# A change to a kernel

A Trainium2 kernel in raw Bass. Each change is traced through the code before it is run; then its result is given, and at the end why.

## The inputs

From the reference program:

~~~python
kernel_name = 'mk_cond_resid_d4_seqx_r4_03d825'
~~~

The reference program's inputs, by name, type and shape:

~~~text
x: float32 [64, 64, 512]
itok_B_1_198: int32 [64]
itok_B_0_7: int32 [64]
itok_B_0_6: int32 [64]
itok_B_0_3: int32 [64]
L0_cond_weights: float32 [200, 64, 64]
L1_cond_weights: float32 [8, 64, 64]
L2_cond_W: float32 [512, 512]
L2_cond_A: float32 [8, 16, 512]
L2_cond_Bm: float32 [8, 512, 16]
L2_cond_scalings: float32 [8]
L3_cond_W_base: float32 [512, 512]
L3_cond_Wt: float32 [512, 512]
L3_cond_A: float32 [4, 16, 512]
L3_cond_B_w: float32 [4, 512, 16]
L3_cond_Wp: float32 [512, 512]
L3_cond_scaling: float32 [4]
~~~

## The kernel

This version passes the check below.

~~~python
from contextlib import ExitStack
import concourse.bass as bass
from concourse import mybir
F32 = mybir.dt.float32
F32R = mybir.dt.float32r
I32 = mybir.dt.int32
ALU = mybir.AluOpType
ACT = mybir.ActivationFunctionType
ET = mybir.EngineType
NP = 32
KC = 4
NX = 4
NS = 4
NTA = 4
NV = 8
NM = 4
NY = 4
NO = 3
NU = 2
WARM = 5
QB = 4
NQ = NP // QB
VL = 4
CL_POOL = (0, 3)
A3T, B2T, B3T, A2T = 0, 256, 768, 1024
WA_COLS = 1536
ID, MB, MK, SC2, SC3, I2 = 0, 128, 130, 134, 135, 136
CC_COLS = 200
VROWS = 576
RG = 4
def build(nc, xT, wa, cc, w2, wbt, wt, wpt, w0t, w1, ivec, ireg, out):
    vd = nc.dram_tensor("v_table", (2 * VROWS, 512), F32).ap()
    vdh, vdl = vd[0:VROWS], vd[VROWS:2 * VROWS]
    with ExitStack() as ctx:
        def sb(name, shape, dt=F32):
            return ctx.enter_context(nc.sbuf_tensor(name, shape, dt))
        def sem(name):
            return ctx.enter_context(nc.semaphore(name))
        X = sb("X", [128, NX, 2, KC, 128])
        XS = sb("XS", [128, NS, KC, 256], F32R)
        FH = sb("FH", [128, KC, 512], F32R)
        FL = sb("FL", [128, KC, 512], F32R)
        TA2 = sb("TA2", [128, 8, 8, 16], F32R)
        TE = sb("TE", [128, 4, 8, 16], F32R)
        TAP = sb("TAP", [128, NTA, 8, 64], F32R)
        VP = sb("VP", [128, NV, 512], F32R)
        G3S = VP[:, :, :].rearrange("p (k h) n -> p k h n", h=2)
        BD0 = sb("BD0", [128, 2 * QB, 128])
        BD1 = sb("BD1", [128, 2 * QB, 128])
        W1I = sb("W1I", [128, 8, 64])
        MS = sb("MS", [128, NM, 2, 128], F32R)
        YS = sb("YS", [128, NY, 2, 512], F32R)
        W2S = YS
        OUT = sb("OUT", [128, NO, 2, 512])
        WPT = OUT[:, 0:2, :, :].rearrange("p a b n -> p (a b) n")
        B2S = sb("B2S", [128, KC, 2, 128], F32R)
        B3S = sb("B3S", [128, KC, 2, 64], F32R)
        A3S = sb("A3S", [128, KC, 2, 64], F32R)
        CU = sb("CU", [128, NU, 256])
        DU = sb("DU", [128, NU, 256])
        UU = sb("UU", [128, NU, 128])
        US = sb("US", [128, NU, 2, 128], F32R)
        WA = sb("WA", [128, WA_COLS])
        CC = sb("CC", [128, CC_COLS])
        W2 = sb("W2", [128, KC, 512])
        G3 = sb("G3", [128, KC, 512])
        WT = sb("WT", [128, KC, 512])
        T = WT
        W1R = sb("W1R", [128, 8, 64])
        PT = sb("PT", [128, KC, 2, 64])
        PTS = sb("PTS", [128, KC, 2, 64], F32R)
        HB = sb("HB", [128, 128], F32R)
        BPM = sb("BPM", [128, 4, 128], F32R)
        T3 = sb("T3", [128, 2, 512])
        BC = T3[:, 0, :]
        V3T = sb("V3T", [128, 2, 512], F32R)
        V2U = sb("V2U", [128, 512])
        PST = V2U
        WPS = sb("WPS", [128, KC, 2, 512], F32R)
        VTS = WPS
        IV = sb("IV", [128, 65], I32)
        IX = sb("IX", [128, 32], I32)
        IR = sb("IR", [1, 256], I32)
        bank = {n: ctx.enter_context(nc.psum_tensor(n, [128, 512], F32))
                for n in ("Y0", "Y1", "Y2", "Z0", "Z1", "U0", "U1", "M")}
        FB = [bank[n] for n in ("Y0", "Y1", "Z0", "Z1")]
        V2B, PB, V3B, BPB, PSB = bank["Y2"], bank["U0"], bank["U1"], bank["M"], bank["M"]
        CB = [bank[n] for n in ("U0", "U1", "M", "Y2")]
        BASEB, BTB = bank["U0"], bank["U1"]
        LASTB = [bank[f"Y{(NP - 3) % 3}"], bank[f"Y{(NP - 2) % 3}"]]
        def yb(i):
            return bank[f"Y{i % 3}"]
        def zb(i):
            return bank[f"Z{i % 2}"]
        def ub(i):
            return bank[f"U{i % 2}"]
        def f32(ap):
            return ap.bitcast(F32)
        def wa_k(at, n, k):
            return WA[:, at + n * k:at + n * (k + 1)]
        def ta2(h):
            return TA2[:, :, :, :].rearrange("p a (k h) r -> p h k a r", h=2)[:, h]
        def te(h):
            return TE[:, :, :, :].rearrange("p e (k h) r -> p h k e r", h=2)[:, h]
        def columns(h):
            return slice(256 * h, 256 * h + 256)
        sc2, sc3 = CC[:, SC2:SC2 + 1], CC[:, SC3:SC3 + 1]
        a2v = WA[:, A2T:A2T + 512].rearrange("p (k a r) -> p k a r", k=KC, a=8)
        b2v = WA[:, B2T:B2T + 512].rearrange("p (k n) -> p k n", k=KC)
        a3v = WA[:, A3T:A3T + 256].rearrange("p (k n) -> p k n", k=KC)
        b3v = WA[:, B3T:B3T + 256].rearrange("p (k n) -> p k n", k=KC)
        ptb = PB[:, 0:256].rearrange("p (k n) -> p k n", k=KC)
        btb = BTB[:, 0:256].rearrange("p (k e r) -> p k e r", k=KC, e=4)
        dma_ir, dma_iv, dma_cc, dma_wa, dma_a2t, dma_w1, dma_vt = (
            sem(f"dma_{n}") for n in ("ir", "iv", "cc", "wa", "a2t", "w1", "vt"))
        dma_w2 = [sem(f"dma_w2_{k}") for k in range(KC)]
        dma_wbt = [sem(f"dma_wbt_{k}") for k in range(KC)]
        dma_wt = [sem(f"dma_wt_{k}") for k in range(KC)]
        dma_wpt = [sem(f"dma_wpt_{k}") for k in range(KC)]
        dma_x = [sem(f"dma_x{s}") for s in range(NX)]
        dma_out = [sem(f"dma_out{s}") for s in range(NO)]
        dma_v = [sem(f"dma_v{s}") for s in range(NV)]
        dma_bd = [sem(f"dma_bd{s}") for s in range(2)]
        pe_warm, pe_ps, pe_p, pe_v3, pe_bp, pe_v2, pe_c, pe_base, pe_f, pe_bt = (
            sem(f"pe_{n}") for n in ("warm", "ps", "p", "v3", "bp", "v2", "c", "base", "f", "bt"))
        pe_m, pe_lr1, pe_main, pe_lr2, pe_left, pe_last = (
            sem(f"pe_{n}") for n in ("m", "lr1", "main", "lr2", "left", "last"))
        act_w2h, act_g3h, act_b2h, act_b3h, act_a3h, act_wth, act_pst, act_wph, act_pt, act_v3x, act_bph, act_v3h = (
            sem(f"act_{n}") for n in ("w2h", "g3h", "b2h", "b3h", "a3h", "wth", "pst", "wph", "pt", "v3x", "bph", "v3h"))
        act_a2h, act_v2u, act_ch, act_bc, act_fh, act_bth = (
            sem(f"act_{n}") for n in ("a2h", "v2u", "ch", "bc", "fh", "bth"))
        act_xh, act_mh, act_cu, act_uh, act_yh, act_out, act_last = (
            sem(f"act_{n}") for n in ("xh", "mh", "cu", "uh", "yh", "out", "last"))
        dve_zero, dve_g2, dve_g3, dve_g3h, dve_w2l, dve_g3l, dve_b2l, dve_b3l, dve_ix = (
            sem(f"dve_{n}") for n in ("zero", "g2", "g3", "g3h", "w2l", "g3l", "b2l", "b3l", "ix"))
        dve_wpl, dve_ptl, dve_v3a, dve_bpl, dve_bpm, dve_v3l, dve_a2l, dve_t, dve_cl = (
            sem(f"dve_{n}") for n in ("wpl", "ptl", "v3a", "bpl", "bpm", "v3l", "a2l", "t", "cl"))
        dve_fl, dve_btl, dve_w1i, dve_a3l, dve_wtl = (sem(f"dve_{n}") for n in ("fl", "btl", "w1i", "a3l", "wtl"))
        dve_xl, dve_tap, dve_ml, dve_du, dve_uu, dve_ul, dve_yl, dve_out = (
            sem(f"dve_{n}") for n in ("xl", "tap", "ml", "du", "uu", "ul", "yl", "out"))
        pool_zero, pool_cl, pool_bd = (sem(f"pool_{n}") for n in ("zero", "cl", "bd"))
        def wait_cl(eng, e):
            if e in CL_POOL:
                eng.wait_ge(pool_cl, CL_POOL.index(e) + 1)
            else:
                eng.wait_ge(dve_cl, e + 1 - sum(j < e for j in CL_POOL))
        def wait_out_slot(eng, g):
            if g >= NO:
                eng.wait_ge(dma_out[g % NO], 16 * (g // NO))
        I0R, I1R, IAR, IER = 0, 64, 128, 192
        def table_rows(eng_t, off, count, most):
            return nc.values_load_multi_w_load_instructions(
                IR[0:1, off:off + count], engines=[eng_t], min_val=0, max_val=most,
                skip_runtime_bounds_check_because="rows of the adapter tables, by the reference")[1]
        block = ctx.enter_context(nc.Block())
        @block.sync
        def _(sp):
            def load_x(g):
                if g >= NX:
                    sp.wait_ge(dve_xl, 2 * (g - NX) + 2)
                sp.dma_start(X[:, g % NX, :, :, :], xT[g]).then_inc(dma_x[g % NX], 16)
            def load_w2(k):
                sp.dma_start(W2[:, k, :], w2[:, k, :]).then_inc(dma_w2[k], 16)
            def load_g3(k):
                sp.dma_start(G3[:, k, :], wbt[:, k, :]).then_inc(dma_wbt[k], 16)
            sp.dma_start(CC[:, :], cc).then_inc(dma_cc, 16)
            load_w2(0)
            load_w2(1)
            load_g3(1)
            sp.dma_start(WA[:, 0:A2T], wa[:, 0:A2T]).then_inc(dma_wa, 16)
            for k in range(KC):
                sp.dma_start(WT[:, k, :], wt[:, k, :]).then_inc(dma_wt[k], 16)
            for k in range(KC):
                sp.dma_start(WPT[:, k, :], wpt[:, k, :]).then_inc(dma_wpt[k], 16)
            rows = {}
            def load_rows(q):
                a = table_rows(ET.SP, I0R + 2 * QB * q, 2 * QB, 199)
                b = table_rows(ET.SP, I1R + 2 * QB * q, 2 * QB, 7)
                for j in range(2 * QB):
                    rows[2 * QB * q + j] = (a[j], b[j])
            def load_w0(i):
                if i >= 2 * QB:
                    sp.wait_ge(pe_m, i - 2 * QB + 1)
                for b in range(2):
                    h = slice(64 * b, 64 * b + 64)
                    sp.dma_start(BD0[h, i % (2 * QB), h],
                                 w0t[bass.DynSlice(rows[2 * i + b][0], 1), :, :].rearrange("o r n -> (o r) n")
                                 ).then_inc(dma_bd[(i // QB) % 2], 16)
            def load_w1(i):
                for b in range(2):
                    h = slice(64 * b, 64 * b + 64)
                    sp.dma_start(BD1[h, i % (2 * QB), h],
                                 W1I[h, bass.DynSlice(rows[2 * i + b][1], 1), :].rearrange("p o n -> p (o n)")
                                 ).then_inc(dma_bd[(i // QB) % 2], 16)
            for k in range(2, KC):
                load_g3(k)
                load_w2(k)
            for h in range(2):
                sp.dma_start(W1R[64 * h:64 * h + 64, :, :], w1).then_inc(dma_w1, 16)
            load_x(0)
            sp.dma_start(WA[:, A2T:WA_COLS], wa[:, A2T:WA_COLS]).then_inc(dma_a2t, 16)
            load_x(1)
            sp.wait_ge(dma_ir, 16)
            sp.wait_ge(pool_zero, 1)
            load_rows(0)
            for i in range(QB):
                load_w0(i)
            sp.wait_ge(dve_w1i, 1)
            for i in range(QB):
                load_w1(i)
            sp.wait_ge(dve_v3l, 1)
            sp.dma_start(vd.rearrange("(h r) n -> r h n", h=2)[512:576], f32(V3T[0:64, :, :])).then_inc(dma_vt, 16)
            for e in range(4):
                sp.wait_ge(act_ch, e + 1)
                sp.dma_start(vdh[128 * e:128 * e + 128], f32(VTS[:, e, 0, :])).then_inc(dma_vt, 16)
            for e in (0, 1, 2, 3):
                wait_cl(sp, e)
                sp.dma_start(vdl[128 * e:128 * e + 128], f32(VTS[:, e, 1, :])).then_inc(dma_vt, 16)
            for g in range(2, NX):
                load_x(g)
            load_rows(1)
            for i in range(QB, 2 * QB):
                load_w0(i)
                load_w1(i)
            for g in range(NP // 2 - 2):
                if g + NX < NP // 2:
                    load_x(g + NX)
                if g + QB < NP // 2:
                    if g % 2 == 0:
                        load_rows(g // 2 + 2)
                    for i in (2 * g + 2 * QB, 2 * g + 2 * QB + 1):
                        load_w0(i)
                        load_w1(i)
                sp.wait_ge(act_out, 2 * g + 2)
                sp.dma_start(out[256 * g:256 * g + 256, :].rearrange("(j p) n -> p j n", p=128),
                             OUT[:, g % NO, :, :]).then_inc(dma_out[g % NO], 16)
            for i in range(NP - 4, NP - 2):
                sp.wait_ge(act_out, i + 1)
                sp.dma_start(out[128 * i:128 * i + 128, :], OUT[:, (i // 2) % NO, i % 2, :]
                             ).then_inc(dma_out[(i // 2) % NO], 16)
            i, slot = NP - 2, (NP // 2 - 1) % NO
            sp.wait_ge(dve_out, 1)
            sp.dma_start(out[128 * i:128 * i + 128, :], OUT[:, slot, 0, :]).then_inc(dma_out[slot], 16)
            i = NP - 1
            sp.wait_ge(act_last, 1)
            sp.dma_start(out[128 * i:128 * i + 128, columns(0)], OUT[:, slot, 1, columns(0)]
                         ).then_inc(dma_out[slot], 16)
            for s in range(NO):
                parts = [2 if g == NP // 2 - 2 else 3 if g == NP // 2 - 1 else 1 for g in range(s, NP // 2, NO)]
                sp.wait_ge(dma_out[s], 16 * sum(parts))
        @block.tensor
        def _(pe):
            pe.wait_ge(dve_zero, 1)
            z = UU[:, :, :].rearrange("p a n -> p (a n)")
            for n in range(WARM):
                pe.matmul(V2B[:, 0:256], UU[:, 0, :], z, start=True, stop=True)
            pe.matmul(V2B[:, 0:128], UU[:, 0, :], z[:, 0:128], start=True, stop=True).then_inc(pe_warm, 1)
            def f_terms(k, l, r, c):
                return pe.matmul(FB[c][:, :], W2S[:, k, l, 128 * c:128 * c + 128], G3S[:, k, r, :],
                                 start=(k + l + r == 0), stop=(k == KC - 1 and r == 1))
            def f_high(k):
                if k == 0:
                    pe.wait_ge(dve_g3h, 1)
                else:
                    pe.wait_ge(act_g3h, k)
                    pe.wait_ge(act_w2h, k + 2)
                for c in (1, 2, 3, 0):
                    if k == 0 and c < 2:
                        pe.wait_ge(act_w2h, 2 - c)
                    f_terms(k, 0, 0, c)
            def f_low2(k):
                pe.wait_ge(dve_w2l, k + 1)
                for c in range(KC):
                    f_terms(k, 1, 0, c)
            def f_low3(k):
                pe.wait_ge(dve_g3l, k + 1)
                for c in range(KC):
                    f_terms(k, 0, 1, c)
            def v2(k):
                pe.wait_ge(dve_g3l, k + 1)
                for l, r in ((0, 0), (0, 1), (1, 0)):
                    last = pe.matmul(V2B[:, :], B2S[:, k, l, :], G3S[:, k, r, :],
                                     start=(k + l + r == 0), stop=(k == KC - 1 and l == 1))
                return last
            f_high(0)
            f_low3(0)
            f_low2(0)
            f_high(1)
            f_low2(1)
            f_low3(1)
            pe.wait_ge(dve_b2l, 1)
            pe.wait_ge(pe_warm, 1)
            v2(0)
            v2(1)
            pe.wait_ge(dve_a3l, 1)
            for k in range(KC):
                pe.wait_ge(dve_wtl, k + 1)
                for r, half in enumerate((FH, FL)):
                    last = pe.matmul(PSB[:, :], A3S[:, k, :, :].rearrange("p h n -> p (h n)"), half[:, k, :],
                                     start=(k + r == 0), stop=(k + r == KC))
            last.then_inc(pe_ps, 1)
            pe.wait_ge(dve_b3l, 1)
            for k in range(KC):
                pe.wait_ge(dve_wpl, k + 1)
                for r in range(2):
                    last = pe.matmul(V3B[:, :], B3S[:, k, :, :].rearrange("p h n -> p (h n)"), WPS[:, k, r, :],
                                     start=(k + r == 0), stop=(k + r == KC))
            last.then_inc(pe_v3, 1)
            pe.wait_ge(act_pst, 1)
            pe.wait_ge(dma_cc, 16)
            for c in range(KC):
                last = pe.matmul(ptb[:, c, :], PST[:, 128 * c:128 * c + 128], CC[:, I2:I2 + 64],
                                 start=True, stop=True)
            last.then_inc(pe_p, 1)
            f_high(2)
            f_low2(2)
            f_low3(2)
            pe.wait_ge(act_pt, 2)
            pe.wait_ge(dma_wa, 16)
            for k in range(KC):
                last = pe.matmul(BPB[:, 0:128], PT[:, k, :, :].rearrange("p o n -> p (o n)"), wa_k(B2T, 128, k),
                                 start=(k == 0), stop=(k == KC - 1))
            last.then_inc(pe_bp, 1)
            v2(2)
            v2(3).then_inc(pe_v2, 1)
            pe.wait_ge(dve_bpm, 1)
            pe.wait_ge(dve_v3l, 1)
            for e in range(4):
                if e == 3:
                    pe.wait_ge(act_v2u, 1)
                pe.matmul(CB[e][:, :], BPM[:, e, :], V3T[:, 0, :], start=True, stop=False)
                pe.matmul(CB[e][:, :], BPM[:, e, :], V3T[:, 1, :], start=False, stop=True).then_inc(pe_c, 1)
            pe.wait_ge(dve_ptl, 1)
            pe.wait_ge(dve_w2l, KC)
            pe.wait_ge(dve_t, 1)
            for k in range(KC):
                for r in range(2):
                    last = pe.matmul(BASEB[:, :], PTS[:, k, :, :].rearrange("p h n -> p (h n)"), W2S[:, k, r, :],
                                     start=(k + r == 0), stop=(k + r == KC))
            last.then_inc(pe_base, 1)
            for c in range(KC):
                f_terms(KC - 1, 0, 0, c)
                f_terms(KC - 1, 1, 0, c)
                f_terms(KC - 1, 0, 1, c).then_inc(pe_f, 1)
            pe.wait_ge(act_bc, 1)
            pe.wait_ge(dve_t, 2)
            for c in range(KC):
                last = pe.matmul(BTB[:, 64 * c:64 * c + 64], BC[:, 128 * c:128 * c + 128], CC[:, I2:I2 + 64],
                                 start=True, stop=True)
            last.then_inc(pe_bt, 1)
            def main(i):
                pe.wait_ge(dve_xl, i + 1)
                if i == 2:
                    pe.wait_ge(dve_t, 4)
                elif i >= 3:
                    pe.wait_ge(dve_yl, i - 2)
                for k in range(KC):
                    if i == 0:
                        pe.wait_ge(dve_fl, k + 1)
                    hi, lo = XS[:, i % NS, k, 0:128], XS[:, i % NS, k, 128:256]
                    pe.matmul(yb(i)[:, :], hi, FH[:, k, :], start=(k == 0), stop=False)
                    pe.matmul(yb(i)[:, :], hi, FL[:, k, :], start=False, stop=False)
                    last = pe.matmul(yb(i)[:, :], lo, FH[:, k, :], start=False, stop=False)
                last.then_inc(pe_main, 1)
            def m(j):
                pe.wait_ge(pool_bd, 2 * j // QB + 1)
                if j == 0:
                    pe.wait_ge(dve_t, 3)
                else:
                    pe.wait_ge(dve_ml, j)
                for b in range(2):
                    s = (2 * j + b) % (2 * QB)
                    pe.matmul(bank["M"][:, 128 * b:128 * b + 128], BD0[:, s, :], BD1[:, s, :],
                              start=True, stop=True).then_inc(pe_m, 1)
            def lr1(i):
                pe.wait_ge(dve_xl, i + 1)
                pe.wait_ge(dve_tap, i + 1)
                if i >= 2:
                    pe.wait_ge(dve_du, i - 1)
                for k in range(KC):
                    last = pe.matmul(ub(i)[:, 0:256],
                                     TAP[:, i % NTA, 2 * k:2 * k + 2, :].rearrange("p h n -> p (h n)"),
                                     XS[:, i % NS, k, :], start=(k == 0), stop=(k == KC - 1))
                last.then_inc(pe_lr1, 1)
            def lr2(i):
                pe.wait_ge(dve_ul, i + 1)
                pe.wait_ge(dma_v[i % NV], 16 * (i // NV + 1))
                pe.matmul(yb(i)[:, :], US[:, i % NU, 0, :], VP[:, i % NV, :], start=False, stop=False)
                pe.matmul(yb(i)[:, :], US[:, i % NU, 1, :], VP[:, i % NV, :], start=False, stop=True
                          ).then_inc(pe_lr2, 1)
            def left_terms(o, i, c):
                mh, ml = MS[:, i % NM, 0, :], MS[:, i % NM, 1, :]
                pe.matmul(o, mh, YS[:, i % NY, 0, c], start=True, stop=False)
                pe.matmul(o, mh, YS[:, i % NY, 1, c], start=False, stop=False)
                return pe.matmul(o, ml, YS[:, i % NY, 0, c], start=False, stop=True)
            def left(i):
                pe.wait_ge(dve_yl, i + 1)
                pe.wait_ge(dve_ml, i // 2 + 1)
                if i >= 2:
                    pe.wait_ge(act_out, i - 1)
                left_terms(zb(i)[:, :], i, slice(0, 512)).then_inc(pe_left, 1)
            main(0)
            m(0)
            main(1)
            lr1(0)
            lr1(1)
            main(2)
            lr2(0)
            lr1(2)
            lr2(1)
            lr1(3)
            m(1)
            for i in range(3, NP - 1):
                main(i)
                lr2(i - 1)
                lr1(i + 1)
                if i % 2 and i > 3:
                    m(i // 2)
                left(i - 3)
            lr2(NP - 2)
            m(NP // 2 - 1)
            left(NP - 4)
            main(NP - 1)
            lr2(NP - 1)
            left(NP - 3)
            left(NP - 2)
            pe.wait_ge(dve_yl, NP)
            for h in range(2):
                left_terms(LASTB[h][:, 0:256], NP - 1, columns(h)).then_inc(pe_last, 1)
        @block.scalar
        def _(act):
            def copy(out_, in_):
                return act.activation(out_, in_, ACT.Copy)
            def xh(i):
                g = i // 2
                act.wait_ge(dma_x[g % NX], 16 * (g // NX + 1))
                if i >= NS:
                    act.wait_ge(pe_main, i - NS + 1)
                    act.wait_ge(pe_lr1, i - NS + 1)
                copy(XS[:, i % NS, :, 0:128], X[:, g % NX, i % 2, :, :]).then_inc(act_xh, 1)
            def cu(i):
                act.wait_ge(pe_lr1, i + 1)
                if i >= NU:
                    act.wait_ge(dve_du, i - NU + 1)
                copy(CU[0:64, i % NU, :], ub(i)[64:128, 0:256])
                copy(CU[64:128, i % NU, :], ub(i)[0:64, 0:256]).then_inc(act_cu, 1)
            def uh(i):
                act.wait_ge(dve_uu, i + 1)
                if i >= NU:
                    act.wait_ge(pe_lr2, i - NU + 1)
                for b in range(2):
                    c = slice(64 * b, 64 * b + 64)
                    last = act.activation(US[:, i % NU, 0, c], UU[:, i % NU, c], ACT.Copy,
                                          scale=CC[:, MB + b:MB + b + 1])
                last.then_inc(act_uh, 1)
            def mh(j):
                act.wait_ge(pe_m, 2 * j + 2)
                if 2 * j >= NM:
                    act.wait_ge(pe_left, 2 * j - NM + 2)
                s = 2 * j % NM
                copy(MS[:, s:s + 2, 0, :], bank["M"][:, 0:256].rearrange("p (b n) -> p b n", b=2)).then_inc(act_mh, 1)
            def yh(i):
                act.wait_ge(pe_lr2, i + 1)
                if i >= NY:
                    act.wait_ge(pe_left, i - NY + 1)
                copy(YS[:, i % NY, 0, :], yb(i)[:, :]).then_inc(act_yh, 1)
            def out_copy(i):
                act.wait_ge(pe_left, i + 1)
                wait_out_slot(act, i // 2)
                copy(OUT[:, (i // 2) % NO, i % 2, :], zb(i)[:, :]).then_inc(act_out, 1)
            def w2h(k):
                act.wait_ge(dve_g2, k + 1)
                copy(W2S[:, k, 0, :], W2[:, k, :]).then_inc(act_w2h, 1)
            def g3h(k):
                act.wait_ge(dve_g3, k + 1)
                copy(G3S[:, k, 0, :], G3[:, k, :]).then_inc(act_g3h, 1)
            def ch(e):
                act.wait_ge(dve_t, e + 1)
                copy(VTS[:, e, 0, :], T[:, e, :]).then_inc(act_ch, 1)
            def fh(c):
                act.wait_ge(pe_f, c + 1)
                copy(FH[:, c, :], FB[c][:, :]).then_inc(act_fh, 1)
            act.dma_start(G3[:, 0, :], wbt[:, 0, :]).then_inc(dma_wbt[0], 16)
            act.wait_ge(dma_w2[0], 16)
            copy(W2S[:, 0, 0, 128:512], W2[:, 0, 128:512]).then_inc(act_w2h, 1)
            act.wait_ge(dve_g2, 1)
            copy(W2S[:, 0, 0, 0:128], W2[:, 0, 0:128]).then_inc(act_w2h, 1)
            w2h(1)
            g3h(1)
            act.wait_ge(dma_wa, 16)
            copy(B2S[:, :, 0, :], b2v).then_inc(act_b2h, 1)
            copy(A3S[:, :, 0, :], a3v).then_inc(act_a3h, 1)
            copy(B3S[:, :, 0, :], b3v).then_inc(act_b3h, 1)
            for k in range(KC):
                act.wait_ge(dma_wt[k], 16)
                copy(FH[:, k, :], WT[:, k, :]).then_inc(act_wth, 1)
            for k in range(KC):
                act.wait_ge(dma_wpt[k], 16)
                copy(WPS[:, k, 0, :], WPT[:, k, :]).then_inc(act_wph, 1)
            act.wait_ge(pe_ps, 1)
            copy(PST[:, :], PSB[:, :]).then_inc(act_pst, 1)
            g3h(2)
            w2h(2)
            act.wait_ge(pe_v3, 1)
            copy(T3[0:64, 0, :], V3B[64:128, :])
            copy(T3[64:128, 0, :], V3B[0:64, :]).then_inc(act_v3x, 1)
            act.wait_ge(pe_p, 1)
            copy(PTS[:, :, 0, :], ptb).then_inc(act_pt, 1)
            copy(PT[:, :, :, :], ptb.rearrange("p k (o n) -> p k o n", o=1).broadcast_to([128, KC, 2, 64])
                 ).then_inc(act_pt, 1)
            g3h(3)
            act.wait_ge(dma_cc, 16)
            act.wait_ge(dve_v3a, 1)
            act.activation(V3T[:, 0, :], T3[:, 1, :], ACT.Copy, scale=sc3).then_inc(act_v3h, 1)
            w2h(3)
            act.wait_ge(pe_bp, 1)
            copy(HB[:, :], BPB[:, 0:128]).then_inc(act_bph, 1)
            act.wait_ge(dma_a2t, 16)
            copy(ta2(0), a2v).then_inc(act_a2h, 1)
            act.wait_ge(pe_v2, 1)
            act.activation(V2U[:, :], V2B[:, :], ACT.Copy, scale=sc2).then_inc(act_v2u, 1)
            xh(0)
            ch(0)
            ch(1)
            ch(2)
            ch(3)
            act.wait_ge(pe_base, 1)
            copy(BC[:, :], BASEB[:, :]).then_inc(act_bc, 1)
            for c in range(KC):
                fh(c)
            act.wait_ge(pe_bt, 1)
            copy(te(0), btb).then_inc(act_bth, 1)
            xh(1)
            mh(0)
            xh(2)
            cu(0)
            cu(1)
            uh(0)
            uh(1)
            xh(3)
            yh(0)
            xh(4)
            yh(1)
            cu(2)
            xh(5)
            uh(2)
            for i in range(3, NP):
                cu(i)
                if i % 2 == 0:
                    mh(i // 2 - 1)
                if i > 3:
                    out_copy(i - 4)
                uh(i)
                if i + 3 < NP:
                    xh(i + 3)
                yh(i - 1)
            mh(NP // 2 - 1)
            out_copy(NP - 4)
            yh(NP - 1)
            out_copy(NP - 3)
            slot = (NP // 2 - 1) % NO
            act.wait_ge(pe_last, 1)
            wait_out_slot(act, NP // 2 - 1)
            copy(OUT[:, slot, 1, columns(0)], LASTB[0][:, 0:256]).then_inc(act_last, 1)
            act.wait_ge(dve_out, 2)
            act.dma_start(out[128 * (NP - 1):128 * NP, columns(1)], OUT[:, slot, 1, columns(1)]
                          ).then_inc(dma_out[slot], 16)
        @block.vector
        def _(dve):
            rows = {}
            def load_rows(g):
                a = table_rows(ET.DVE, IAR + 2 * RG * g, 2 * RG, 7)
                e = table_rows(ET.DVE, IER + 2 * RG * g, 2 * RG, 3)
                for b in range(2 * RG):
                    rows[2 * RG * g + b] = (a[b], e[b])
            def minus(dst, src, high):
                return dve.tensor_tensor(dst, src, f32(high), ALU.subtract)
            def xl(i):
                dve.wait_ge(act_xh, i + 1)
                minus(XS[:, i % NS, :, 128:256], X[:, (i // 2) % NX, i % 2, :, :],
                      XS[:, i % NS, :, 0:128]).then_inc(dve_xl, 1)
            def tap(i):
                if i >= NTA:
                    dve.wait_ge(pe_lr1, i - NTA + 1)
                if i == 0:
                    dve.wait_ge(dve_btl, 1)
                    dve.wait_ge(dve_a2l, 1)
                for b in range(2):
                    a, e = rows[2 * i + b]
                    c = 32 * b
                    dve.tensor_copy(TAP[:, i % NTA, :, c:c + 16],
                                    TA2[:, bass.DynSlice(a, 1), :, :].rearrange("p o k r -> p (o k) r"))
                    last = dve.tensor_copy(TAP[:, i % NTA, :, c + 16:c + 32],
                                           TE[:, bass.DynSlice(e, 1), :, :].rearrange("p o k r -> p (o k) r"))
                last.then_inc(dve_tap, 1)
            def du(i):
                dve.wait_ge(act_cu, i + 1)
                if i >= NU:
                    dve.wait_ge(dve_uu, i - NU + 1)
                dve.tensor_tensor(DU[:, i % NU, :], ub(i)[:, 0:256], CU[:, i % NU, :], ALU.add).then_inc(dve_du, 1)
            def uu(i):
                dve.wait_ge(dve_du, i + 1)
                if i == 0:
                    dve.wait_ge(pe_warm, 1)
                if i >= NU:
                    dve.wait_ge(act_uh, i - NU + 1)
                    dve.wait_ge(dve_ul, i - NU + 1)
                d = DU[:, i % NU, :]
                dve.tensor_tensor(UU[:, i % NU, :], d[:, 0:128], d[:, 128:256], ALU.add).then_inc(dve_uu, 1)
            def ul(i):
                dve.wait_ge(act_uh, i + 1)
                for b in range(2):
                    c = slice(64 * b, 64 * b + 64)
                    last = dve.scalar_tensor_tensor(out=US[:, i % NU, 1, c], in0=UU[:, i % NU, c],
                                                    scalar=CC[:, MB + b:MB + b + 1],
                                                    in1=f32(US[:, i % NU, 0, c]), op0=ALU.mult, op1=ALU.subtract)
                last.then_inc(dve_ul, 1)
            def ml(j):
                dve.wait_ge(act_mh, j + 1)
                s = 2 * j % NM
                minus(MS[:, s:s + 2, 1, :], bank["M"][:, 0:256].rearrange("p (b n) -> p b n", b=2),
                      MS[:, s:s + 2, 0, :]).then_inc(dve_ml, 1)
            def yl(i):
                dve.wait_ge(act_yh, i + 1)
                minus(YS[:, i % NY, 1, :], yb(i)[:, :], YS[:, i % NY, 0, :]).then_inc(dve_yl, 1)
            def g2(k):
                d = W2[:, k, 128 * k:128 * k + 128]
                dve.wait_ge(dma_w2[k], 16)
                dve.tensor_tensor(d, d, CC[:, ID:ID + 128], ALU.add).then_inc(dve_g2, 1)
            def g3(k):
                d = G3[:, k, 128 * k:128 * k + 128]
                dve.wait_ge(dma_wbt[k], 16)
                dve.tensor_tensor(d, d, CC[:, ID:ID + 128], ALU.add).then_inc(dve_g3, 1)
            def w2l(k):
                dve.wait_ge(act_w2h, k + 2)
                minus(W2S[:, k, 1, :], W2[:, k, :], W2S[:, k, 0, :]).then_inc(dve_w2l, 1)
            def g3l(k):
                if k == 0:
                    dve.wait_ge(dve_g3h, 1)
                else:
                    dve.wait_ge(act_g3h, k)
                minus(G3S[:, k, 1, :], G3[:, k, :], G3S[:, k, 0, :]).then_inc(dve_g3l, 1)
            def t(e):
                dve.wait_ge(pe_c, e + 1)
                if e == 0:
                    dve.wait_ge(act_v2u, 1)
                dve.scalar_tensor_tensor(out=T[:, e, :], in0=CB[e][:, :], scalar=sc2, in1=V2U[:, :],
                                         op0=ALU.mult, op1=ALU.add).then_inc(dve_t, 1)
            def cl(e):
                dve.wait_ge(act_ch, e + 1)
                minus(VTS[:, e, 1, :], T[:, e, :], VTS[:, e, 0, :]).then_inc(dve_cl, 1)
            def fl(c):
                dve.wait_ge(act_fh, c + 1)
                minus(FL[:, c, :], FB[c][:, :], FH[:, c, :]).then_inc(dve_fl, 1)
            dve.memset(UU[:, :, :], 0.0).then_inc(dve_zero, 1)
            dve.wait_ge(dma_cc, 16)
            g3(0)
            dve.wait_ge(dve_g3, 1)
            dve.tensor_copy(G3S[:, 0, 0, :], G3[:, 0, :]).then_inc(dve_g3h, 1)
            g2(0)
            g3l(0)
            w2l(0)
            g2(1)
            g3(1)
            w2l(1)
            g3l(1)
            dve.wait_ge(act_b2h, 1)
            minus(B2S[:, :, 1, :], b2v, B2S[:, :, 0, :]).then_inc(dve_b2l, 1)
            dve.wait_ge(act_a3h, 1)
            minus(A3S[:, :, 1, :], a3v, A3S[:, :, 0, :]).then_inc(dve_a3l, 1)
            dve.wait_ge(act_b3h, 1)
            minus(B3S[:, :, 1, :], b3v, B3S[:, :, 0, :]).then_inc(dve_b3l, 1)
            dve.wait_ge(dma_iv, 16)
            dve.tensor_scalar(IX[:, :], IV[:, 0:32], 16.0, None, ALU.mult)
            dve.tensor_scalar(IV[:, 32:64], IV[:, 32:64], 128.0, None, ALU.mult).then_inc(dve_ix, 1)
            dve.wait_ge(dve_ix, 1)
            dve.tensor_tensor(IX[:, :], IX[:, :], IV[:, 32:64], ALU.add).then_inc(dve_ix, 1)
            dve.wait_ge(dve_ix, 2)
            dve.tensor_tensor(IX[:, :], IX[:, :], IV[:, 64:65].broadcast_to([128, 32]), ALU.add
                              ).then_inc(dve_ix, 1)
            for k in range(KC):
                dve.wait_ge(act_wth, k + 1)
                minus(FL[:, k, :], WT[:, k, :], FH[:, k, :]).then_inc(dve_wtl, 1)
            for k in range(KC):
                dve.wait_ge(act_wph, k + 1)
                minus(WPS[:, k, 1, :], WPT[:, k, :], WPS[:, k, 0, :]).then_inc(dve_wpl, 1)
            g3(2)
            g2(2)
            g3(3)
            g3l(2)
            w2l(2)
            g2(3)
            dve.wait_ge(dma_w1, 32)
            dve.tensor_tensor(W1I[:, :, :], W1R[:, :, :],
                              CC[:, I2:I2 + 64].rearrange("p (o n) -> p o n", o=1).broadcast_to([128, 8, 64]),
                              ALU.add).then_inc(dve_w1i, 1)
            dve.wait_ge(act_v3x, 1)
            dve.tensor_tensor(T3[:, 1, :], V3B[:, :], T3[:, 0, :], ALU.add).then_inc(dve_v3a, 1)
            g3l(3)
            dve.wait_ge(act_pt, 2)
            minus(PTS[:, :, 1, :], PT[:, :, 0, :], PTS[:, :, 0, :]).then_inc(dve_ptl, 1)
            dve.wait_ge(act_v3h, 1)
            dve.scalar_tensor_tensor(out=V3T[:, 1, :], in0=T3[:, 1, :], scalar=sc3, in1=f32(V3T[:, 0, :]),
                                     op0=ALU.mult, op1=ALU.subtract).then_inc(dve_v3l, 1)
            dve.wait_ge(act_bph, 1)
            minus(HB[64:128, :], BPB[64:128, 0:128], HB[64:128, :]).then_inc(dve_bpl, 1)
            dve.wait_ge(dve_bpl, 1)
            dve.tensor_tensor(BPM[:, :, :], f32(HB[:, :]).rearrange("p (o n) -> p o n", o=1).broadcast_to([128, 4, 128]),
                              CC[:, MK:MK + 4].rearrange("p (e o) -> p e o", o=1).broadcast_to([128, 4, 128]),
                              ALU.mult).then_inc(dve_bpm, 1)
            w2l(3)
            t(0)
            t(1)
            t(2)
            t(3)
            cl(1)
            cl(2)
            xl(0)
            for c in range(KC):
                fl(c)
            dve.wait_ge(act_bth, 1)
            minus(te(1), btb, te(0)).then_inc(dve_btl, 1)
            xl(1)
            dve.wait_ge(act_a2h, 1)
            minus(ta2(1), a2v, ta2(0)).then_inc(dve_a2l, 1)
            dve.wait_ge(dma_ir, 16)
            load_rows(0)
            tap(0)
            tap(1)
            xl(2)
            tap(2)
            ml(0)
            tap(3)
            load_rows(1)
            du(0)
            uu(0)
            du(1)
            uu(1)
            ul(0)
            ul(1)
            tap(4)
            xl(3)
            yl(0)
            xl(4)
            yl(1)
            du(2)
            uu(2)
            xl(5)
            ul(2)
            for i in range(3, NP):
                du(i)
                uu(i)
                if i % 2 == 0:
                    ml(i // 2 - 1)
                ul(i)
                if i + 2 < NP:
                    if (i + 2) % RG == 0:
                        load_rows((i + 2) // RG)
                    tap(i + 2)
                if i + 3 < NP:
                    xl(i + 3)
                yl(i - 1)
            ml(NP // 2 - 1)
            yl(NP - 1)
            i = NP - 2
            dve.wait_ge(pe_left, i + 1)
            wait_out_slot(dve, i // 2)
            dve.tensor_copy(OUT[:, (i // 2) % NO, 0, :], zb(i)[:, :]).then_inc(dve_out, 1)
            dve.wait_ge(pe_last, 2)
            dve.tensor_copy(OUT[:, (i // 2) % NO, 1, columns(1)], LASTB[1][:, 0:256]).then_inc(dve_out, 1)
        @block.gpsimd
        def _(pool):
            def gather_v(i):
                if i >= VL:
                    pool.wait_ge(pe_lr2, i - VL + 1)
                pool.indirect_dma_start(out=f32(VP[:, i % NV, :]), out_offset=None, in_=vd,
                                        in_offset=bass.IndirectOffsetOnAxis(ap=IX[:, i:i + 1], axis=0)
                                        ).then_inc(dma_v[i % NV], 16)
            def diagonals(q):
                pool.wait_ge(dma_bd[q % 2], 16 * 4 * QB * (q // 2 + 1))
                r = slice(QB * (q % 2), QB * (q % 2) + QB)
                pool.tensor_tensor(BD0[:, r, :], BD0[:, r, :],
                                   CC[:, ID:ID + 128].rearrange("p (o n) -> p o n", o=1).broadcast_to([128, QB, 128]),
                                   ALU.add).then_inc(pool_bd, 1)
            def cl(e):
                pool.wait_ge(act_ch, e + 1)
                pool.tensor_tensor(VTS[:, e, 1, :], T[:, e, :], f32(VTS[:, e, 0, :]), ALU.subtract).then_inc(pool_cl, 1)
            pool.dma_start(IR[:, :], ireg).then_inc(dma_ir, 16)
            pool.dma_start(IV[:, :], ivec).then_inc(dma_iv, 16)
            pool.memset(BD0[:, :, :], 0.0)
            pool.memset(BD1[:, :, :], 0.0).then_inc(pool_zero, 1)
            pool.wait_ge(dma_cc, 16)
            cl(CL_POOL[0])
            pool.wait_ge(dve_xl, 1)
            cl(CL_POOL[1])
            diagonals(0)
            pool.wait_ge(dve_ix, 3)
            pool.wait_ge(dma_vt, 16 * 9)
            pool.wait_ge(pe_f, KC)
            for i in range(VL):
                gather_v(i)
            diagonals(1)
            for i in range(VL, NP):
                if i % QB == 1 and i // QB >= 2:
                    diagonals(i // QB)
                gather_v(i)
def kernel(x, itok_B_1_198, itok_B_0_7, itok_B_0_6, itok_B_0_3, L0_cond_weights, L1_cond_weights,
           L2_cond_W, L2_cond_A, L2_cond_Bm, L2_cond_scalings, L3_cond_W_base, L3_cond_Wt, L3_cond_A,
           L3_cond_B_w, L3_cond_Wp, L3_cond_scaling):
    import numpy as np
    import concourse.bacc as bacc
    from concourse.bass_utils import run_bass_kernel_spmd
    f = lambda a: np.asarray(a)
    x = f(x)
    i0, i1, ia, ie = (f(a) for a in (itok_B_1_198, itok_B_0_7, itok_B_0_6, itok_B_0_3))
    def chunks(m):
        n = m.shape[1]
        return m.reshape(4, 128, n).transpose(1, 0, 2).reshape(128, 4 * n)
    a2, b2, a3, b3 = f(L2_cond_A), f(L2_cond_Bm), f(L3_cond_A), f(L3_cond_B_w)
    wa = np.concatenate([
        chunks(a3.transpose(2, 0, 1).reshape(512, 64)),
        chunks(b2.transpose(1, 0, 2).reshape(512, 128)),
        chunks(b3.transpose(1, 0, 2).reshape(512, 64)),
        chunks(a2.transpose(2, 0, 1).reshape(512, 128))], axis=1)
    p = np.arange(128)
    masks = ((p // 32) % 2)[:, None] == np.arange(2)[None, :]
    mk = ((p // 16) % 4)[:, None] == np.arange(4)[None, :]
    sc2 = np.repeat(f(L2_cond_scalings), 16)[:, None]
    sc3 = np.concatenate([np.repeat(f(L3_cond_scaling), 16)] * 2)[:, None]
    eye = np.eye(64, dtype=np.float32)
    cc = np.concatenate([np.eye(128, dtype=np.float32), masks.astype(np.float32), mk.astype(np.float32),
                         sc2, sc3, np.concatenate([eye, eye])], axis=1)
    xT = x.reshape(4096, 512).T.reshape(4, 128, 16, 2, 128).transpose(2, 1, 3, 0, 4)
    layer = (p // 16) % 2
    icon = ((p // 64) * VROWS + layer * 512 + p % 16)[:, None].astype(np.int32)
    two, zero = (np.repeat(v.reshape(32, 2).T, 16, axis=0).reshape(2, 16, 32) for v in (ie, np.zeros_like(ie)))
    one = np.repeat(ia.reshape(32, 2).T, 16, axis=0).reshape(2, 16, 32)
    ivec = np.concatenate([
        np.concatenate([np.stack([one, two], axis=1).reshape(64, 32)] * 2),
        np.concatenate([np.stack([two, zero], axis=1).reshape(64, 32)] * 2),
        icon], axis=1)
    ireg = np.concatenate([i0, i1, ia, ie])[None, :]
    arrays = {
        "xT": xT, "wa": wa, "cc": cc,
        "w2": chunks(f(L2_cond_W)), "wbt": chunks(f(L3_cond_W_base).T),
        "wt": chunks(f(L3_cond_Wt)), "wpt": chunks(f(L3_cond_Wp).T),
        "w0t": f(L0_cond_weights).transpose(0, 2, 1),
        "w1": f(L1_cond_weights).transpose(1, 0, 2),
        "ivec": ivec, "ireg": ireg,
    }
    arrays = {n: np.ascontiguousarray(a) for n, a in arrays.items()}
    nc = bacc.Bacc("TRN2", target_bir_lowering=False, num_devices=1)
    ap = {n: nc.dram_tensor(n, a.shape, mybir.dt.from_np(a.dtype), kind="ExternalInput").ap()
          for n, a in arrays.items()}
    out = nc.dram_tensor("out", (64, 64, 512), F32, kind="ExternalOutput").ap()
    for n in ("w2", "wbt", "wt", "wpt"):
        ap[n] = ap[n].rearrange("p (k n) -> p k n", k=4)
    build(nc, **ap, out=out.rearrange("b c t -> (b c) t"))
    r = run_bass_kernel_spmd(nc, [arrays], core_ids=[0])
    return r.results[0]["out"]
~~~

## The check

Each version is built for the chip and then run in the instruction-level simulator with its race detector on. The run must end, and the outputs must be finite and agree with the reference within bounds. A version can fail by a data race, a semaphore race, a deadlock, NaN or inf, wrong values, a read of memory that it has not written, or a refusal by the build. The simulator fills memory that was never written with NaN and refuses most reads of bytes that still belong to an earlier tile. The race detector takes semaphore waits and drains, with what follows from them, as order. Queue order serves between TensorE's matmuls and transposes, except in the row-tile case below; on another engine it does not order a compute instruction's write after an earlier compute instruction's read, whatever the distance. It also counts as data races, when nothing orders them, two engines on one PSUM bank and 32-partition quadrant, reads included; two matmuls from different row tiles of one tiling mode into one bank and quadrant; and two Pool instructions in which different Q7 cores both read or both write the same 16 partitions, the cores being counted from each operand's start partition. A wait on an engine's compute instruction covers its earlier compute instructions. Most reads of SBUF or PSUM bytes last written under another tensor's name are refused, padding included.

## Change 1, to the kernel above

~~~diff
--- before.py
+++ after.py
@@ -239,7 +239,7 @@
                 sp.dma_start(out[128 * i:128 * i + 128, :], OUT[:, (i // 2) % NO, i % 2, :]
                              ).then_inc(dma_out[(i // 2) % NO], 16)
             i, slot = NP - 2, (NP // 2 - 1) % NO
-            sp.wait_ge(dve_out, 1)
+            sp.wait_ge(act_out, i + 1)
             sp.dma_start(out[128 * i:128 * i + 128, :], OUT[:, slot, 0, :]).then_inc(dma_out[slot], 16)
             i = NP - 1
             sp.wait_ge(act_last, 1)
@@ -388,17 +388,15 @@
                 pe.matmul(yb(i)[:, :], US[:, i % NU, 0, :], VP[:, i % NV, :], start=False, stop=False)
                 pe.matmul(yb(i)[:, :], US[:, i % NU, 1, :], VP[:, i % NV, :], start=False, stop=True
                           ).then_inc(pe_lr2, 1)
-            def left_terms(o, i, c):
-                mh, ml = MS[:, i % NM, 0, :], MS[:, i % NM, 1, :]
-                pe.matmul(o, mh, YS[:, i % NY, 0, c], start=True, stop=False)
-                pe.matmul(o, mh, YS[:, i % NY, 1, c], start=False, stop=False)
-                return pe.matmul(o, ml, YS[:, i % NY, 0, c], start=False, stop=True)
             def left(i):
                 pe.wait_ge(dve_yl, i + 1)
                 pe.wait_ge(dve_ml, i // 2 + 1)
                 if i >= 2:
                     pe.wait_ge(act_out, i - 1)
-                left_terms(zb(i)[:, :], i, slice(0, 512)).then_inc(pe_left, 1)
+                mh, ml = MS[:, i % NM, 0, :], MS[:, i % NM, 1, :]
+                pe.matmul(zb(i)[:, :], mh, YS[:, i % NY, 0, :], start=True, stop=False)
+                pe.matmul(zb(i)[:, :], mh, YS[:, i % NY, 1, :], start=False, stop=False)
+                pe.matmul(zb(i)[:, :], ml, YS[:, i % NY, 0, :], start=False, stop=True).then_inc(pe_left, 1)
             main(0)
             m(0)
             main(1)
@@ -420,13 +418,19 @@
             lr2(NP - 2)
             m(NP // 2 - 1)
             left(NP - 4)
+            left(NP - 3)
             main(NP - 1)
             lr2(NP - 1)
-            left(NP - 3)
             left(NP - 2)
-            pe.wait_ge(dve_yl, NP)
+            i = NP - 1
+            mh, ml = MS[:, i % NM, 0, :], MS[:, i % NM, 1, :]
             for h in range(2):
-                left_terms(LASTB[h][:, 0:256], NP - 1, columns(h)).then_inc(pe_last, 1)
+                o, c = LASTB[h][:, 0:256], columns(h)
+                pe.wait_ge(act_yh, NP + h)
+                pe.matmul(o, mh, YS[:, i % NY, 0, c], start=True, stop=False)
+                pe.matmul(o, ml, YS[:, i % NY, 0, c], start=False, stop=False)
+                pe.wait_ge(dve_yl, NP + h)
+                pe.matmul(o, mh, YS[:, i % NY, 1, c], start=False, stop=True).then_inc(pe_last, 1)
         @block.scalar
         def _(act):
             def copy(out_, in_):
@@ -556,13 +560,16 @@
                 yh(i - 1)
             mh(NP // 2 - 1)
             out_copy(NP - 4)
-            yh(NP - 1)
             out_copy(NP - 3)
+            i = NP - 1
+            act.wait_ge(pe_lr2, NP)
+            for h in range(2):
+                copy(YS[:, i % NY, 0, columns(h)], yb(i)[:, columns(h)]).then_inc(act_yh, 1)
+            out_copy(NP - 2)
             slot = (NP // 2 - 1) % NO
             act.wait_ge(pe_last, 1)
-            wait_out_slot(act, NP // 2 - 1)
             copy(OUT[:, slot, 1, columns(0)], LASTB[0][:, 0:256]).then_inc(act_last, 1)
-            act.wait_ge(dve_out, 2)
+            act.wait_ge(dve_out, 1)
             act.dma_start(out[128 * (NP - 1):128 * NP, columns(1)], OUT[:, slot, 1, columns(1)]
                           ).then_inc(dma_out[slot], 16)
         @block.vector
@@ -761,11 +768,11 @@
                     xl(i + 3)
                 yl(i - 1)
             ml(NP // 2 - 1)
-            yl(NP - 1)
-            i = NP - 2
-            dve.wait_ge(pe_left, i + 1)
+            i = NP - 1
+            for h in range(2):
+                dve.wait_ge(act_yh, NP + h)
+                minus(YS[:, i % NY, 1, columns(h)], yb(i)[:, columns(h)], YS[:, i % NY, 0, columns(h)]).then_inc(dve_yl, 1)
             wait_out_slot(dve, i // 2)
-            dve.tensor_copy(OUT[:, (i // 2) % NO, 0, :], zb(i)[:, :]).then_inc(dve_out, 1)
             dve.wait_ge(pe_last, 2)
             dve.tensor_copy(OUT[:, (i // 2) % NO, 1, columns(1)], LASTB[1][:, 0:256]).then_inc(dve_out, 1)
         @block.gpsimd
~~~

### Trace

**Step 1. The diff, hunk by hunk.**
- SP: the store of row block 30 now waits `act_out >= i + 1` = 31 instead of `dve_out >= 1`. It touches OUT slot 15 % 3 = 0.
- PE: `left_terms` is folded into `left`. It touches MS, YS, zb and `pe_left`.
- PE tail: `left(NP - 3)` moves ahead of `main(NP - 1)`. The last product is split over h, with waits on `act_yh` 32/33 and `dve_yl` 32/33, and its terms are reordered. It touches LASTB, MS slot 3 and YS slot 3.
- ACT tail: `yh(31)` becomes two half copies, placed after `out_copy(29)`. `out_copy(30)` is added, one slot wait goes, and the `dve_out` wait becomes 1.
- DVE tail: `yl(31)` becomes two halves. The copy of block 30 out of zb(30) and its `pe_left` wait are removed.

**Step 2. Store of block 30.** Does 31 on `act_out` mean block 30? `out_copy` runs for i = 3+1..31 as 0..27, then 28, 29, 30: 31 increments, in order on one engine. Value 31 is the completion of `out_copy(30)`, which writes `OUT[:, 0, 0, :]`. The earlier SP waits use at most 30. No block is stored early.

**Step 3. Folding `left_terms`.** The three matmuls keep their order (mh·hi, mh·lo, ml·hi), flags and operands. The result is identical.

**Step 4. The moved `left(29)`: could it deadlock?** It waits `dve_yl >= 30`, `dve_ml >= 15` and `act_out >= 28`.
- `yl(29)` runs in DVE trip 30.
- `ml(14)` runs in DVE trip 30.
- `out_copy(27)` runs in ACT trip 31 after `cu(31)`, which needs `pe_lr1` 32. `lr1(31)` is issued in PE trip 30, and so is `left(27)`.

None of these needs `main(31)`. DVE trip 31 needs `act_cu` 32 and, for `yl(30)`, `act_yh` 31, which needs `lr2(30)`, already ahead on PE. Then `left(30)` waits `dve_yl` 31, `dve_ml` 16 and `act_out` 29. `ml(15)` needs `mh(15)`, and that needs `m(15)`, issued before `left(28)`. `out_copy(28)` needs only `left(28)`. The chain advances.

**Step 5. Last product: banks and old readers.** LASTB is [Y2, Y0], since 29 % 3 = 2 and 30 % 3 = 0, while yb(31) is Y1.
- Y2's last readers are `yh(29)` and `yl(29)`, and `left(29)` has waited `dve_yl` 30.
- Y0's last readers are `yh(30)` and `yl(30)`. `left(30)` has waited `dve_yl` 31.

The removed up-front wait `dve_yl >= 32` is therefore not needed for these banks. MS slot 3 comes from `mh(15)`/`ml(15)`, covered by `left(30)`'s `dve_ml` 16. Each bank receives `start=True` once and then two accumulating terms with the same region. As the Trainium skill's PSUM page states, the first clears the bits and the following ones add. The sum contains hi·hi, lo·hi and hi·lo, as before.

**Step 6. Semaphore counts.** `yh(0..30)` gives `act_yh` 31, and the halves make 32 and 33. `yl(0..30)` gives 31, then 32 and 33. PE waits `NP + h` on both: half 0's high part needs 32, its low part 32, and half 1 needs 33 each. The counts match, and each semaphore has one incrementing engine.

**Step 7. ACT half copies: YS and Y1.** The explicit wait `pe_left >= 28` for YS slot 3 is gone with `yh(31)`. The preceding `out_copy(29)` waits `pe_left >= 30`, which covers `left(27)`, the slot's last reader. The source has `act.wait_ge(pe_lr2, NP)`, so Y1 is complete. This reuse is covered.

**Step 8. Who uses Y1 between the two half copies?** ACT runs:

`copy(YS[:, i % NY, 0, columns(h)], yb(i)[:, columns(h)]).then_inc(act_yh, 1)` for h = 0, 1.

No wait stands between the two. DVE runs for h = 0:

`dve.wait_ge(act_yh, NP + h)`, i.e. 32, then `minus(..., yb(i)[:, columns(h)], ...)`.

Value 32 is the completion of ACT's h = 0 copy only. The h = 1 copy, reading Y1 columns 256..511 on all four quadrants, follows at once. DVE's h = 0 subtraction reads Y1 columns 0..255 on all four quadrants. Both halves lie in the same 2 KiB bank: 512 fp32 per partition.

Does anything order ACT h = 1 against DVE h = 0? ACT waits on no DVE semaphore between them: the next ACT wait is `out_copy(30)`'s `pe_left`, after h = 1. DVE waits for 33 only before its own h = 1 subtraction. No order exists either way. The skill's PSUM page says two engines on one bank and quadrant collide, disjoint columns and read-against-read included, and the stated check counts it as a data race. In the former code `yl(31)` waited for the single whole-bank copy, so the two readers were ordered. This follows to a failure.

**Step 9. Is this pair really simultaneous?** The detector goes by order rather than luck of timing, and the same release of `act_yh` 32 that frees DVE is when ACT starts h = 1. Overlap is also expected in time. DVE's earlier work, `ml(15)`, needs only `mh(15)`, which ACT did well before, so DVE will normally be waiting.

**Step 10. Output tail.**
- `out_copy(30)` waits `pe_left` 31 and `wait_out_slot` for g = 15: `dma_out[0] >= 80`, from g = 0, 3, 6, 9, 12. That also covers the ACT copy for block 31, whose own slot wait was removed.
- DVE keeps its slot wait.
- `dve_out` now rises once, and ACT waits 1 before its DMA.
- ACT reads Y2 under `pe_last` 1 while PE writes Y0 and DVE later reads Y0: different banks.
- Final `parts` for slot 0 stay 5 + 3 = 8, matching three stores for g = 15.

**Step 11. DVE removal.** The dropped `pe_left >= 31` wait went with the zb(30) read, which ACT now performs under its own wait. DVE's remaining read of Y0 has `pe_last >= 2`.

**Step 12. Weighing.** Deadlock, counts, slots and arithmetic all close. One fault stays open and exists on every schedule: ACT's second half copy of Y1 and DVE's first half subtraction from Y1 are unordered on one bank and the same quadrants. The race detector is expected to report a PSUM bank conflict there.

Verdict before the run: it fails with a data race (chance of passing: 4 in 100).

### Result

The version failed with a data race.

~~~text
PsumBankConflict: PSUM bank conflict (core 0): DVE READ(Y1) and the earlier Activation READ(Y1) both use PSUM bank 1, partitions 0-31, and nothing orders them: the earlier instruction is Activation instruction #278 and engine DVE is only synchronized with Activation instructions through #277.
Prior Instruction I-3169 : ACT Activation out=[dt.float32r@YS_set+3328:[[4096, 128], [1, 256]]] in=[dt.float32@Y1_set+256:[[512, 128], [1, 256]], 0, 1, 0] func=ActivationFunctionType.Copy  update:S[act_yh]++1
Current Instruction I-4954 : DVE TensorTensor wait:S[act_yh]>=32 out=[dt.float32r@YS_set+3584:[[4096, 128], [1, 256]]] in=[dt.float32@Y1_set:[[512, 128], [1, 256]], dt.float32@YS_set+3072:[[4096, 128], [1, 256]]] op=AluOpType.subtract  update:S[dve_yl]++1
~~~

## Trying a fix

Step 8 found this fault. Activation #278 is the h = 1 half copy, reading Y1 from column 256. The DVE subtraction reads Y1 from column 0 after `act_yh` >= 32, which covers Activation only through #277. DVE must wait for both half copies, 33, before its first read.

~~~diff
--- before.py
+++ after.py
@@ -771,5 +771,5 @@
             i = NP - 1
             for h in range(2):
-                dve.wait_ge(act_yh, NP + h)
+                dve.wait_ge(act_yh, NP + 1)
                 minus(YS[:, i % NY, 1, columns(h)], yb(i)[:, columns(h)], YS[:, i % NY, 0, columns(h)]).then_inc(dve_yl, 1)
             wait_out_slot(dve, i // 2)
~~~

With 33 awaited, both ACT reads of Y1 finish before either DVE read. The count is reached: 31 full copies plus two halves, and neither half waits on DVE's tail, so no cycle forms. PE still starts the high half at 32, in Y2. The main remaining risk is a hidden semaphore race on `dma_out[0]`; the store of block 30 follows ACT's own wait for 80, so its increment comes after the counted ones. Chance of passing: 93 in 100.

The patched version passed the check.

The run confirms that no conflict or other fault is left in the patched version under the check; it was not run on a chip. The wait for 33 cures the fault by putting both ACT reads before both DVE reads. It gives up DVE's first subtraction beside ACT's second copy. The split of the high half for PE stays. A wait for `dve_yl` at 32 before ACT's second half copy could mend it too; no run tested that.

## Why change 1 failed

The rule comes from the check and from the Trainium skill's PSUM page: two engines may not use one bank and 32-partition quadrant unordered, reads and disjoint columns included. In the first kernel, one whole-bank copy preceded the single `act_yh` increment that `yl(31)` awaited.

A chip would be harmed when the reads overlap: that page records ScalarE-read against VectorE-read raising `PSUM_COLLISION`, with mostly wrong data.

The trace in hindsight. The forecast was right. Step 8 decided it, and step 9 rightly treated the lack of order, not timing, as decisive. One clause of step 4 is too narrow: `out_copy(28)` needs not only `left(28)` but also its slot wait, `dma_out[2] >= 64`, which the stores of groups 2, 5, 8 and 11 meet, the last after `act_out` 24, so the conclusion of no deadlock stands. The counts of steps 2, 6 and 10 hold: 28 + 3 = 31 increments of `act_out`, 31 + 2 of `act_yh` and of `dve_yl`, `dma_out[0]` at 80 after five groups, and 5 + 3 = 8 parts. The message settles step 8 and the lack of order in step 9, not that step's expected overlap in time. It does not by itself settle the moved `left(NP - 3)` or the output tail, but both also stand in the patched version, which passed. The trace named no second fault, and none showed once the first was mended.

To carry over. When one PSUM evacuation read by two engines is split into column halves with a semaphore increment per half, check whether the first engine's second half still reads the bank while the second engine is released onto its first half. Disjoint columns and read-only access do not separate them; different banks, different 32-partition quadrants or a wait do.
